# A change to a kernel

A Trainium2 kernel in raw Bass. Each change is traced through the code before it is run; then its result is given, and at the end why.

## The inputs

From the reference program:

~~~python
kernel_name = 'mk_decoder_preln_d2_seqx_r4_845cf4'
~~~

The reference program's inputs, by name, type and shape:

~~~text
x: float32 [8, 112, 512]
ctx_512: float32 [8, 375, 128]
L0_attn_Wq: float32 [512, 2048]
L0_attn_bq: float32 [2048]
L0_attn_Wk: float32 [512, 512]
L0_attn_bk: float32 [512]
L0_attn_Wv: float32 [512, 512]
L0_attn_bv: float32 [512]
L0_attn_Wo: float32 [2048, 512]
L0_attn_bo: float32 [512]
L0_attn_sinks: float32 [32]
L0_xattn_Wq: float32 [2048, 512]
L0_xattn_w_kc_q: float32 [16, 128, 384]
L0_xattn_w_kc_kv: float32 [16, 128, 128]
L0_xattn_W_qr: float32 [16, 384, 64]
L0_xattn_W_kr: float32 [16, 128, 64]
L0_xattn_Wo: float32 [512, 2048]
L0_ffn_w_fc: float32 [2048, 512]
L0_ffn_w_proj: float32 [512, 2048]
L1_attn_Wq: float32 [2048, 512]
L1_attn_Wk: float32 [512, 512]
L1_attn_Wv: float32 [512, 512]
L1_attn_Wo: float32 [512, 2048]
L1_xattn_Wq: float32 [512, 512]
L1_xattn_Wkv_expand: float32 [1024, 128]
L1_xattn_Wout: float32 [512, 512]
L1_ffn_Wg: float32 [2, 512, 8]
L1_ffn_bg: float32 [2, 8]
L1_ffn_Wup: float32 [6, 512, 256]
L1_ffn_bup: float32 [6, 256]
L1_ffn_Wsw: float32 [6, 256, 256]
L1_ffn_bsw: float32 [6, 256]
L1_ffn_Wdn: float32 [6, 256, 512]
L1_ffn_bdn: float32 [6, 512]
L1_ffn_Wsu: float32 [512, 512]
L1_ffn_bsu: float32 [512]
L1_ffn_Wsa: float32 [256, 256]
L1_ffn_bsa: float32 [256]
L1_ffn_Wsd: float32 [512, 512]
L1_ffn_bsd: float32 [512]
~~~

## The kernel

This version passes the check below. Parts that the changes do not touch are left out, as marked.

~~~python
from contextlib import ExitStack
from itertools import islice
import numpy as np
import concourse.bass as bass
from concourse import mybir
F = mybir.dt.float32
R = mybir.dt.float32r
A = mybir.AluOpType
ACT = mybir.ActivationFunctionType
AX = mybir.AxisListType
NB, S, D, L = 8, 112, 512, 375
T = NB * S
P, NT = 128, NB * S // 128
HT = 4 * S
# ... lines 15 to 53 left out
def build(nc, g):
    where, order = stream_plan()
    piece = {}
# ... lines 57 to 61 left out
    with ExitStack() as ctx:
# ... lines 63 to 81 left out
        XT = at("XT", [128, 2, 4, T], R, rXT)
        QO = at("QO", [128, 17, 8, S], F, rQO)
        Kt = at("Kt", [128, 4, T], F, rKV)
        V = at("V", [S, NB, D], F, rKV + 4 * T * 4)
# ... lines 86 to 89 left out
        PS = ctx.enter_context(nc.psum_tensor("PS", [128, 8, 512], F))
# ... lines 91 to 125 left out
        PT = [at(f"PT{i}", [S, 8, S], F, rSCR + 14464 + i * 3584) for i in range(2)]
# ... lines 127 to 191 left out
        def done(sem, *point, by=1):
            count[sem] = count.get(sem, 0) + by
            assert live[0] or (sem, point) not in value, (sem, point)
            value[sem, point] = count[sem]
            return handle(sem), by
        def landed(sem, *point):
            return done(sem, *point, by=16)
        def upon(sem, *point):
            return handle(sem), value[sem, point] if live[0] else 1
# ... lines 201 to 206 left out
        def psv(bank, p0=0, p1=128):
            return PS[p0:p1, bank, 0:HT].rearrange("p (b s) -> p b s", b=4)
        def pairv(bank, p=S):
            return PS[0:p, bank:bank + 2, 0:HT].rearrange("p i (j s) -> p i j s", j=4)
        def mm3(e, out, lh, ll, rh, rl, start, stop):
            e.matmul(out, lh, rh, start=start, stop=False)
            e.matmul(out, lh, rl, start=False, stop=False)
            return e.matmul(out, ll, rh, start=False, stop=stop)
# ... lines 215 to 227 left out
        def slot(k):
            return HL[cut_no[k] % NHL]
# ... lines 230 to 238 left out
        def round_w(e, k):
            n = width(k)
            e.wait_ge(*upon(f"sp_stg{k % NSTG}", k))
            if cut_no[k] >= NHL:
                e.wait_ge(*upon(*freed[cuts[cut_no[k] - NHL]]))
            e.activation(slot(k)[:, 0, 0:n], stg[k % NSTG][:, 0:n], ACT.Copy).then_inc(*done("act_w", k))
        def rest_w(e, k):
            n = width(k)
            e.wait_ge(*upon("act_w", k))
            e.tensor_tensor(slot(k)[:, 1, 0:n], stg[k % NSTG][:, 0:n], slot(k)[:, 0, 0:n].bitcast(F),
                            A.subtract).then_inc(*done(*low_part(k)))
        def has_w(e, k):
            e.wait_ge(*upon(*low_part(k)))
            return slot(k)
# ... lines 253 to 269 left out
        def ln_hi(e, tag, t, bank):
            e.wait_ge(*upon("pe_ln", tag, t))
            e.activation(XTt(0, t), k4(bank), ACT.Copy).then_inc(*done("act_ln", tag, t, "hi"))
# ... lines 273 to 278 left out
        def pe_proj0(e):
# ... lines 280 to 299 left out
            for vh in range(2):
# ... lines 301 to 303 left out
                ln_turn(e, "x", 4 + vh, xn[vh], 4 + vh)
            for u, (kind, i, half) in enumerate(units0):
                w = slot(piece[kind, i][0])
                if u < 2 or (u > 3 and half == 0):
                    has_w(e, piece[kind, i][0])
                if u == 0 or u == 2:
                    e.wait_ge(*upon("dve_ln", "x", 3 + 3 * half, "lo"))
                for ab in range(2):
                    e.wait_ge(*(upon("dve_p0", u - 4, ab) if u > 3 else upon("dve_v0", (2 * u + ab) % 4)))
                    for kc in range(4):
                        o = kc * 256 + 128 * ab
                        last = mm3(e, PS[:, 2 * u % 8 + ab, 0:HT], w[:, 0, o:o + 128], w[:, 1, o:o + 128],
                                   XT[:, 0, kc, half * HT:(half + 1) * HT], XT[:, 1, kc, half * HT:(half + 1) * HT],
                                   kc == 0, kc == 3)
                    last.then_inc(*done("pe_p0", u, ab))
                if half == 1:
                    freed[piece[kind, i][0]] = "pe_p0", u, 1
                if u == 0:
                    ln_turn(e, "x", 6, xn[0], 6)
            for b in (4, 5):
                e.wait_ge(*upon("dve_p0", 18, b - 4))
                for vh in range(2):
                    value0(e, b, vh)
        def value0(e, b, vh):
            k = piece["v0", vh][b // 4]
            w = has_w(e, k) if b % 4 == 0 else slot(k)
            for kc in range(4):
                o = kc * 256
                last = mm3(e, PS[0:S, b, vh * 256:(vh + 1) * 256], XT[:, 0, kc, b * S:(b + 1) * S],
                           XT[:, 1, kc, b * S:(b + 1) * S], w[:, 0, o:o + 256], w[:, 1, o:o + 256], kc == 0, kc == 3)
            last.then_inc(*done("pe_v0", b, vh))
            freed[k] = "pe_v0", b, vh
        def value0_out(e, b):
            e.wait_ge(*upon("pe_v0", b, 1))
            e.tensor_tensor(V[:, b, :], PS[0:S, b, :], bv[:, :], A.add).then_inc(*done("dve_v0", b))
        def act_proj0(e):
# ... lines 340 to 344 left out
            round_w(e, 0)
            ln_hi(e, "x", 1, 5)
            round_w(e, 1)
# ... lines 348 to 351 left out
            round_w(e, 2)
# ... lines 353 to 355 left out
            round_w(e, 3)
# ... lines 357 to 359 left out
            for k in (4, 5, 6):
                round_w(e, k)
            for k in range(7, 15):
                round_w(e, k)
# ... lines 364 to 378 left out
        def dve_proj0(e):
# ... lines 380 to 402 left out
            rest_w(e, 0)
# ... lines 404 to 440 left out
        def pool_proj0(e):
            def sums(u):
# ... lines 443 to 446 left out
                else:
                    outs = [Kt[:, 2 * i + ab, half * HT:(half + 1) * HT].rearrange("p (b s) -> p b s", b=4) for ab in range(2)]
# ... lines 449 to 452 left out
            for k in range(1, 4):
                rest_w(e, k)
            for u in range(3):
                sums(u)
            rest_w(e, 4)
            rest_w(e, 5)
            sums(3)
            rest_w(e, 6)
# ... lines 461 to 465 left out
            for u in range(4, 20):
                sums(u)
                if u % 2:
                    rest_w(e, 7 + (u - 5) // 2)
        U0, W0, U1 = 32, 16, 16
# ... lines 471 to 482 left out
        def pe_att0(e):
            def scores(w):
# ... lines 485 to 493 left out
                for h in range(4):
                    for ab in range(2):
                        for i in range(4):
                            p = slice(32 * i, 32 * i + 32)
                            last = e.matmul(bank0(i)[:, h, 0:S], QO[p, 1 + w, 2 * h + ab, :],
# ... lines 499 to 501 left out
            def less(u):
# ... lines 503 to 506 left out
                last.then_inc(*done("pe_a0", "sub", u))
# ... lines 508 to 513 left out
            def values(u):
# ... lines 515 to 517 left out
                for i in range(2):
                    last = e.matmul(PS[64 * i:64 * i + 64, 6 + u % 2, 0:HT], V[:, b, (kvh + i) * 64:(kvh + i) * 64 + 64],
                                    PT[u % 2][:, 4 * i:4 * i + 4, :], start=True, stop=True)
# ... lines 521 to 543 left out
        def fill_kz(e, stage, b, src, kz):
            for i in range(4):
                p = slice(32 * i, 32 * i + 32)
                last = e.activation(kz[p, :, i, :], src[p, :, b * S:(b + 1) * S], ACT.Copy)
            last.then_inc(*done(stage, "kz", b))
        def act_att0(e):
            def turned(u):
# ... lines 551 to 553 left out
                e.activation(PT[u % 2][:, :, :].rearrange("p (i j) s -> p i j s", i=2), pairv(4),
                             ACT.Copy).then_inc(*done("act_a0", "pt", u))
            def power(u):
# ... lines 557 to 559 left out
                e.wait_ge(*upon("pe_a0", "sub", u))
                e.activation(Sk[k][:, :, :].rearrange("p (i j) s -> p i j s", i=2), unit0(u), ACT.Exp,
                             scale=0.125).then_inc(*done("act_a0", "exp", u))
            def out(u):
                e.wait_ge(*upon("pe_a0", "pv", u))
                g = 4 * (u % 2)
                e.activation(QO[:, u // 2, g:g + 4, :], psv(6 + u % 2), ACT.Copy).then_inc(*done("act_a0", "o", u))
            e.wait_ge(*upon("pe_ln", "x", NT - 1))
            e.activation(one[:, :], C("ident"), ACT.Copy)
            e.activation(maskR[:, :], C("mask0", S), ACT.Copy).then_inc(*done("act_a0", "mask"))
            for w in range(W0 + 2):
# ... lines 571 to 575 left out
                if w in (2, 3):
                    round_w(e, piece["o0", w - 1][0])
# ... lines 578 to 589 left out
        def dve_att0(e):
            def largest(u):
                k = u % 4
                if u > 3:
                    e.wait_ge(*upon("pe_a0", "sub", u - 4))
# ... lines 595 to 614 left out
        def pool_att0(e):
# ... lines 616 to 620 left out
            for w in range(W0 + 1):
# ... lines 622 to 625 left out
                if w in (2, 3):
                    rest_w(e, piece["o0", w - 1][0])
        def o_src(c, n):
            return QO[:, c // 8:16 + c // 8 - 1:2, c % 8, :] if n == 16 else QO[:, 0:15:2, c, :]
        def o_hi(e, tag, c, n=16):
            if tag == "o0":
                e.wait_ge(*upon("act_a0", "o", 28 + c // 4))
            if tag == "o1":
                e.wait_ge(*upon("act_a1", "o", U1 - 2 + c // 8))
            if c > 3:
                e.wait_ge(*upon(f"pe_{tag}", "c", c - 4))
            e.activation(XT[:, 0, c % 4, :].rearrange("p (b s) -> p b s", b=NB), o_src(c, n),
                         ACT.Copy).then_inc(*done(f"act_{tag}", "hi", c))
        def o_lo(e, tag, c, n=16):
            hi = XT[:, 0, c % 4, :].rearrange("p (b s) -> p b s", b=NB)
            e.wait_ge(*upon(f"act_{tag}", "hi", c))
            e.tensor_tensor(XT[:, 1, c % 4, :].rearrange("p (b s) -> p b s", b=NB), o_src(c, n), hi.bitcast(F),
                            A.subtract).then_inc(*done(f"dve_{tag}", "lo", c))
        def o_mm(e, c, n, t, w, o):
            return mm3(e, PS[:, t, :], XT[:, 0, c % 4, t * P:(t + 1) * P], XT[:, 1, c % 4, t * P:(t + 1) * P],
                       w[:, 0, o:o + 512], w[:, 1, o:o + 512], c == 0, c == n - 1)
        def pe_out(e, tag, kind, n, ln, rows, held, skip_last=False, lows=None, beside=None):
            for c in range(n - 4):
                k = piece[kind, c // 2][0]
                w = has_w(e, k) if c % 2 == 0 else slot(k)
# ... lines 651 to 658 left out
            for t in range(NT):
                side = beside(t) if beside else ()
                for c in range(n - 4, n):
                    k = piece[kind, c // 2][0]
                    if t == 0:
                        if c % 2 == 0:
                            has_w(e, k)
                        e.wait_ge(*(lows(c) if lows else upon(f"dve_{tag}", "lo", c)))
                    last = o_mm(e, c, n, t, slot(k), c % 2 * 512)
# ... lines 668 to 675 left out
            for c in (n - 3, n - 1):
                freed[piece[kind, c // 2][0]] = f"pe_{tag}", "t", NT - 1
            if not skip_last:
                ln_turn(e, ln, NT - 1, rows(NT - 1), NT - 1)
        def residual(e, tag, t, bank=None):
# ... lines 681 to 695 left out
        def act_o0(e):
            for c in range(12):
                o_hi(e, "o0", c + 4)
                if c % 2 and c < 10:
                    round_w(e, piece["o0", 0][0] + 3 + c // 2)
# ... lines 701 to 725 left out
        def pool_o0(e):
            for i in range(3, 8):
                rest_w(e, piece["o0", i][0])
# ... lines 729 to 747 left out
        def qx_at(half, h):
            s = 8 * (h // 8) + 4 * half
            return QO[:, s:s + 4, h % 8, :]
        def kbank(half, e_, hp):
            return (5, 6, 7, 1 if hp < 7 else 4)[2 * half + e_]
        def key_query(e, hp, heads=(0, 1)):
            for e_ in heads:
                k = piece["kq", 2 * hp + e_][0]
# ... lines 756 to 768 left out
        def token_query(e, hp):
            k = piece["qx", hp][0]
# ... lines 771 to 786 left out
        def key_query_out(e, hp):
# ... lines 788 to 790 left out
            e.activation(Cf[hp % 2][:, :], PS[:, 0, 0:128], ACT.Copy).then_inc(*done("act_q", "C", hp))
        def token_query_hi(e, hp):
# ... lines 793 to 795 left out
            e.activation(Mhl[hp % 2][:, 0, :, :], PS[:, 2, :].rearrange("p (k c) -> p k c", k=4),
                         ACT.Copy).then_inc(*done("act_q", "M", hp))
# ... lines 798 to 801 left out
        def key_hi(e, hp):
            if hp > 2:
                e.wait_ge(*upon("pe_q", "k", hp - 3, 1, 1))
            k = piece["kq", 2 * hp][0]
            e.wait_ge(*upon(f"sp_stg{k % NSTG}", k))
            e.activation(Krh[hp % 3][:, 0, :], stg[k % NSTG][:, 576:704], ACT.Copy).then_inc(*done("act_q", "K", hp))
        def key_lo(e, hp):
            k = piece["kq", 2 * hp][0]
# ... lines 810 to 812 left out
        def pe_q(e):
# ... lines 814 to 818 left out
            for st in range(2, 10):
# ... lines 820 to 824 left out
                for half in range(2):
                    if hp:
                        e.wait_ge(*upon("dve_q", "qr", hp - 1, half))
                    elif half:
# ... lines 829 to 831 left out
                    for kc in range(4):
                        if hp == 0 and half == 0 and kc == 2:
                            ln_turn(e, "lnx", NT - 1, xn[0], NT - 1)
                        hs = slice(half * HT, (half + 1) * HT)
                        out = PS[:, 3 + half, 0:HT]
                        terms = ((0, 0), (0, 1), (1, 0))
                        for j, (a, c) in enumerate(terms):
                            last = e.matmul(out, Mhl[i][:, a, kc, :], XT[:, c, kc, hs], start=kc == 0 and j == 0,
# ... lines 840 to 848 left out
                for half in range(2):
# ... lines 850 to 856 left out
                    for j, (a, c) in enumerate(((0, 0), (0, 1), (1, 0))):
                        for e_ in range(2):
                            r0 = slice(64 * e_, 64 * e_ + 64)
                            last = e.matmul(PS[:, kbank(half, e_, hp), 0:HT], kr[r0, a, :], qr[r0, c, :], start=j == 0, stop=j == 2)
# ... lines 861 to 865 left out
        def act_q(e):
            for st in range(2, 10):
# ... lines 868 to 872 left out
                if st > 1:
                    hp = st - 2
                    for half in range(2):
# ... lines 876 to 878 left out
                        e.activation(qrh[half][:, 0, :], PS[:, 3 + half, 0:HT], ACT.Copy).then_inc(*done("act_q", "qr", hp, half))
                if st <= 8:
                    token_query_hi(e, st - 1)
                if st > 1:
                    hp = st - 2
                    for half in range(2):
                        h = 2 * hp + 1
                        e.wait_ge(*upon("pe_q", "k", hp, half, 1))
                        e.activation(qx_at(half, h), psv(kbank(half, 1, hp)), ACT.Copy).then_inc(*done("act_q", "o", hp, half))
        def dve_q(e):
            for st in range(2, 10):
                if st < 8:
                    key_lo(e, st)
                if st > 1:
                    hp = st - 2
                    for half in range(2):
                        e.wait_ge(*upon("act_q", "qr", hp, half))
                        e.tensor_tensor(qrh[half][:, 1, :], PS[:, 3 + half, 0:HT], qrh[half][:, 0, :].bitcast(F),
# ... lines 897 to 928 left out
        def pair_of(u):
            return QO[:, 8 * (u // 4 % 2) + u // 8, 2 * (u % 4):2 * (u % 4) + 2, :]
        def query_parts(e, u):
            i = u // 2 % 2
            q = QO[:, 8 * (u // 4 % 2) + u // 8, 4 * i:4 * i + 4, :]
# ... lines 934 to 941 left out
        def pool_x(e):
            for st in range(UX + 1):
# ... lines 944 to 953 left out
                if st in (6, 12, 18):
                    rest_w(e, piece["ox", st // 6 - 1][0])
        def x_scores(e, u):
# ... lines 957 to 962 left out
            for e_ in range(2):
                i, j = u // 2 % 2, 2 * (u % 2) + e_
                last = mm3(e, PS[0:S, bank + e_, 0:L + 1], qxh[i][:, j, :], qxl[i][:, j, :], kxh[b % 2][:, :],
# ... lines 966 to 1008 left out
        def act_x(e):
            for st in range(UX + 3):
                if 0 <= st - 3 < UX:
# ... lines 1012 to 1015 left out
                    e.activation(PX[u % 2][:, :, :, :].rearrange("p e c s -> p e (c s)"), PS[0:125, 4:6, 0:3 * S],
                                 ACT.Copy).then_inc(*done("act_x", "px", u))
# ... lines 1018 to 1026 left out
                if st in (4, 10, 16):
                    round_w(e, piece["ox", st // 6][0])
# ... lines 1029 to 1062 left out
        first_ox = piece["ox", 0][0]
        def ox_batches(c, part):
            return (0, NB) if c > 3 else (6 * part, 6 + 2 * part)
        def ox_src(c, part):
            b0, b1 = ox_batches(c, part)
            return QO[:, 8 * (c // 8) + b0:8 * (c // 8) + b1, c % 8, :]
        def ox_part(hl, c, part):
            b0, b1 = ox_batches(c, part)
            return XT[:, hl, c % 4, :].rearrange("p (b s) -> p b s", b=NB)[:, b0:b1, :]
        def ox_hi(e, c, part=1):
# ... lines 1073 to 1075 left out
            elif part == 0:
                e.wait_ge(*upon("act_mag", 15))
            e.activation(ox_part(0, c, part), ox_src(c, part), ACT.Copy).then_inc(*done("act_ox", "hi", c, part))
# ... lines 1079 to 1084 left out
        def value_of(e, j):
            k = first_ox + j
            w = has_w(e, k)
            if j == 2:
                e.wait_ge(*upon("dve_x", "o", UX - 1))
            elif j > 2:
                e.wait_ge(*upon("dve_ox", "v", j - 1))
            mm3(e, value_bank(j), w[:, 0, 0:128], w[:, 1, 0:128], w[:, 0, 128:640], w[:, 1, 128:640], True,
                True).then_inc(*done("pe_ox", "v", j))
            freed[k] = "pe_ox", "v", j
        def value_hi(e, j):
# ... lines 1096 to 1098 left out
            e.activation(VX[j % 4][:, 0, :], value_bank(j), ACT.Copy).then_inc(*done("act_ox", "v", j))
# ... lines 1100 to 1171 left out
        def quant_hi(e, t):
            e.wait_ge(*upon("pe_fq", t))
            e.activation(XTt(0, t), k4(q_bank(t)), ACT.Copy).then_inc(*done("act_fq", "hi", t))
# ... lines 1175 to 1181 left out
        def pe_ox(e):
            def product(c, t):
                s = slice(t * P, (t + 1) * P)
                return mm3(e, PS[:, t, :], XT[:, 0, c % 4, s], XT[:, 1, c % 4, s], VX[c % 4][:, 0, :], VX[c % 4][:, 1, :], c == 0,
# ... lines 1186 to 1219 left out
        def act_ox(e):
            round_w(e, first_ox + 3)
            for c in range(OX):
                if c < OX - 3:
                    round_w(e, first_ox + c + 4)
# ... lines 1225 to 1249 left out
        def pool_ox(e):
            for c in range(OX - 2):
                rest_w(e, first_ox + c + 3)
# ... lines 1253 to 1261 left out
        def pe_ffn(e):
            def turn(t, c4):
# ... lines 1264 to 1267 left out
                elif t == 0:
# ... lines 1269 to 1285 left out
            for st in range(NT + 2):
                f, p, r = at_step(st)
                for n in range(4):
                    if f is not None:
                        if n == 0:
                            e.wait_ge(*upon("dve_fq", "lo", f))
                        elif st == 0 and n in (1, 3):
# ... lines 1293 to 1295 left out
                        for kc in range(4):
                            for hl in range(2):
                                last = e.matmul(PS[:, n, :], XT[:, hl, kc, f * P:(f + 1) * P], w_rows(ter, 0, 4 * kc + n),
# ... lines 1299 to 1312 left out
        def act_ffn(e):
            def split(t, c4):
# ... lines 1315 to 1317 left out
                e.activation(YT[c4][:, 0, :, :], k4(4 + c4 % 3), ACT.Copy).then_inc(*done("act_f", "hi", t, c4))
            for st in range(NT + 2):
# ... lines 1320 to 1345 left out
                if st in (4, 5):
                    round_w(e, first_ox + OX + st - 3)
# ... lines 1348 to 1406 left out
        def pool_ffn(e):
            for t in range(NT):
# ... lines 1409 to 1413 left out
                if t in (4, 5):
                    rest_w(e, first_ox + OX + t - 3)
# ... lines 1416 to 1418 left out
        ends1 = {u: piece[kind, i][0] for u, (kind, i, e_, h) in enumerate(units1)}
        ends1 = {k: u for u, k in ends1.items()}
        ended1 = {u: k for k, u in ends1.items()}
        def project(e, w, col, half, bank):
            for kc in range(4):
                o = kc * 256 + col
                last = mm3(e, PS[:, bank, 0:HT], w[:, 0, o:o + 128], w[:, 1, o:o + 128],
                           XT[:, 0, kc, half * HT:(half + 1) * HT], XT[:, 1, kc, half * HT:(half + 1) * HT], kc == 0, kc == 3)
            return last
        def unit1(e, u):
            kind, i, e_, half = units1[u]
            k = piece[kind, i][0]
            if e_ == 0 and (u < 4 or u > 7 and half == 0):
                has_w(e, k)
            if u == 0:
                e.wait_ge(*upon("act_f", "g", NT - 1, 3))
                e.wait_ge(*upon("dve_ln", "lnf", 3, "lo"))
            if u > 7:
                e.wait_ge(*upon("dve_p1", u - 8))
            project(e, slot(k), 128 * e_, half, u % 8).then_inc(*done("pe_p1", u))
            if u in ended1:
                freed[k] = "pe_p1", u
        def pe_proj1(e):
            for u in range(2, len(units1)):
                if u == 3:
                    ln_turn(e, "lnf", NT - 1, xn[0], 7)
# ... lines 1445 to 1470 stand in the diff
                u0, u1 = [rt[u % 2][:, j, :].rearrange("p (b s) -> p b s", b=4) for j in range(2)]
                bank = u % 8
                if u > 1:
                    e.wait_ge(*upon("pool_p1", u - 2))
                e.wait_ge(*upon("pe_p1", u))
                e.tensor_tensor(u0, psv(bank), b4(C("cos1")), A.mult)
                e.tensor_tensor(u1[0:64], psv(bank, 64, 128), b4(C("sin1")[64:128]), A.mult)
                e.tensor_tensor(u1[64:128], psv(bank, 0, 64), b4(C("sin1")[0:64]), A.mult).then_inc(*done("dve_p1", u))
        def pool_proj1(e):
            for u, (kind, i, e_, half) in enumerate(units1):
                u0, u1 = [rt[u % 2][:, j, :].rearrange("p (b s) -> p b s", b=4) for j in range(2)]
                if kind == "q1":
                    h = 2 * i + e_
                    out = q_at(half, h // 8, h % 8)
                else:
                    out = Kt[:, 2 * i + e_, half * HT:(half + 1) * HT].rearrange("p (b s) -> p b s", b=4)
                e.wait_ge(*upon("dve_p1", u))
# ... lines 1488 to 1498 stand in the diff
                    if st > 1:
                        e.wait_ge(*upon("dve_a1", "sub", st - 2))
                    for i in range(2):
                        for j in range(4):
# ... lines 1503 to 1518 stand in the diff
            e.wait_ge(*upon(f"pool_{tag}", "p", u))
            if u:
                e.wait_ge(*upon(f"act_{tag}", "pt", u - 1))
            for h in range(8):
                last = tr(e, PS[0:S, 4 + h // 4, (h % 4) * S:(h % 4 + 1) * S], Sb[u % 4][:, h, :], S)
            last.then_inc(*done(f"pe_{tag}", "tr", u))
        def turned8(e, tag, u):
            if u > 1:
                e.wait_ge(*upon(f"pe_{tag}", "pv", u - 2))
            e.wait_ge(*upon(f"pe_{tag}", "tr", u))
            e.activation(PT[u % 2][:, :, :].rearrange("p (i j) s -> p i j s", i=2), pairv(4),
                         ACT.Copy).then_inc(*done(f"act_{tag}", "pt", u))
        def sum8(e, tag, u):
            k = u % 4
            e.wait_ge(*upon(f"act_{tag}", "exp", u))
            e.tensor_reduce(sm[:, k, :], Sb[k][:, :, :], AX.X, A.add).then_inc(*done(f"dve_{tag}", "sum", u))
            e.wait_ge(*upon(f"dve_{tag}", "sum", u))
            e.reciprocal(rc[:, k, :], sm[:, k, :]).then_inc(*done(f"dve_{tag}", "rc", u))
        def share8(e, tag, u):
            k = u % 4
            e.wait_ge(*upon(f"dve_{tag}", "rc", u))
            e.tensor_tensor(Sb[k][:, :, :], Sb[k][:, :, :], b8(rc[:, k, :]), A.mult).then_inc(*done(f"pool_{tag}", "p", u))
        def act_att1(e):
            for st in range(U1 + 4):
                if 0 <= st - 3 < U1:
                    turned8(e, "a1", st - 3)
                if st < U1:
# ... lines 1546 to 1555 stand in the diff
            for c in range(1, 4):
                o_hi(e, "o1", c)
        def dve_att1(e):
            for st in range(U1 + 1):
                if st < U1:
                    k, bank = st % 4, 2 * (st % 2)
                    sb4 = Sb[k][:, :, :].rearrange("p (i j) s -> p i j s", i=2)
                    e.wait_ge(*upon("pe_a1", "sc", st))
                    e.tensor_reduce(mx[:, k, :], pairv(bank), AX.X, A.max).then_inc(*done("dve_a1", "max", st))
                    if st > 3:
                        e.wait_ge(*upon("pe_a1", "tr", st - 4))
                    e.wait_ge(*upon("dve_a1", "max", st))
                    for i in range(2):
                        last = e.tensor_tensor(sb4[:, i], psv(bank + i, 0, S), b8(mx[:, k, 4 * i:4 * i + 4], 4), A.subtract)
                    last.then_inc(*done("dve_a1", "sub", st))
                if st:
                    sum8(e, "a1", st - 1)
            for c in range(4):
                o_lo(e, "o1", c)
# ... lines 1575 to 1581 stand in the diff
            for c in range(12):
                o_hi(e, "o1", c + 4)
                if c % 2 and c < 11:
                    round_w(e, o1 + c // 2 + 3)
                if c == 6:
                    e.wait_ge(*upon("sp_kc"))
                    e.wait_ge(*upon("pe_a1", "pv", U1 - 1))
                    e.activation(KC[:, 0, :, :], kc_[:, :, :], ACT.Copy).then_inc(*done("act_o1", "kc"))
            k = piece["kv2", 0][0]
            e.wait_ge(*upon("dve_o1", "lo", 15))
            e.wait_ge(*upon(f"sp_stg{k % NSTG}", k))
            e.activation(W2[:, 0, :], stg[k % NSTG][:, :], ACT.Copy).then_inc(*done("act_kv2"))
            for t in range(NT):
                if t == NT - 1:
                    round_w(e, o1 + 10)
                ln_root(e, "ln2", t)
                if t:
                    ln_hi(e, "ln2", t - 1, t - 1)
                if t == 1:
                    round_w(e, o1 + 9)
        def dve_o1(e):
            for c in range(12):
                o_lo(e, "o1", c + 4)
                if c == 6:
                    e.wait_ge(*upon("act_o1", "kc"))
                    e.tensor_tensor(KC[:, 1, :, :], kc_[:, :, :], KC[:, 0, :, :].bitcast(F), A.subtract).then_inc(*done("dve_o1", "kc"))
            for t in range(NT):
                residual(e, "o1", t)
# ... lines 1610 to 1612 left out
        def pool_o1(e):
            o1 = piece["o1", 0][0]
            for k in range(o1 + 3, o1 + 8):
                rest_w(e, k)
            k = piece["kv2", 0][0]
# ... lines 1618 to 1620 left out
            for k in range(o1 + 9, o1 + 11):
                rest_w(e, k)
        def query2(e, u, bank):
            half, i, e_ = u // 4, u // 2 % 2, u % 2
            k = piece["q2", i][0]
            if half == 0 and e_ == 0:
                has_w(e, k)
            project(e, slot(k), 128 * e_, half, bank).then_inc(*done("pe_q2", "q", u))
            if half and e_:
                freed[k] = "pe_q2", "q", u
        def query2_out(e, u, bank):
            half, i, e_ = u // 4, u // 2 % 2, u % 2
            e.wait_ge(*upon("pe_q2", "q", u))
            e.activation(Q2[:, 4 * half:4 * half + 4, 2 * i + e_, :], psv(bank), ACT.Copy).then_inc(*done("act_q2", u))
        def key2(e, c, half, bank):
            mm3(e, PS[:, bank, 0:HT], W2[:, 0, c * 128:(c + 1) * 128], W2[:, 1, c * 128:(c + 1) * 128],
                KC[:, 0, 4 * half:4 * half + 4, :], KC[:, 1, 4 * half:4 * half + 4, :], True, True).then_inc(*done("pe_q2", "k", c, half))
        def value2(e, b, bank):
            mm3(e, PS[0:S, bank, :], KC[:, 0, b, :], KC[:, 1, b, :], W2[:, 0, 512:1024], W2[:, 1, 512:1024], True,
# ... lines 1640 to 1659 left out
        def act_q2(e):
            for c in range(4):
                e.wait_ge(*upon("pe_q2", "k", c, 0))
                e.activation(K2[:, c, 0:HT], PS[:, K_BANK[c], 0:HT], ACT.Copy).then_inc(*done("act_q2", "k", c))
# ... lines 1664 to 1676 left out
        def pe_att2(e):
            def scores(w):
                for i in range(4):
                    if w:
                        e.wait_ge(*upon("act_a2", "exp", 2 * w - 2 + i // 2))
                    e.matmul(PS[0:S, i, 0:HT], one[0:S, 0:S], maskR[:, :].unsqueeze(1).to_broadcast([S, 4, S]), start=True,
# ... lines 1683 to 1690 left out
            def less(u):
                e.wait_ge(*upon("dve_a2", "mx", u))
                for i in range(2):
                    last = e.matmul(PS[0:S, 2 * (u % 2) + i, 0:HT], one[0:S, 0:S], r4(nmr[:, u % 4, 4 * i:4 * i + 4], S),
                                    start=False, stop=True, skip_group_check=True)
                last.then_inc(*done("pe_a2", "sub", u))
            def values(w):
                e.wait_ge(*upon("act_a2", "pt", 2 * w + 1))
                e.wait_ge(*(upon("dve_a2", "lo", w - 1) if w else upon("dve_ln", "ln2", NT - 1, "lo")))
                for c in range(4):
                    for i in range(4):
                        last = e.matmul(PS[32 * i:32 * i + 32, 6, c * S:(c + 1) * S],
                                        V2[:, w, 128 * c + 32 * i:128 * c + 32 * i + 32], PT[i // 2][:, 4 * (i % 2) + c, :],
                                        start=True, stop=True)
                last.then_inc(*done("pe_a2", "pv", w))
            def ahead(w):
# ... lines 1707 to 1713 left out
                elif 4 < w < 8:
                    e.wait_ge(*upon("dve_q2", "v", w - 1))
                    output2(e, w - 5, FILL)
            def between(w):
# ... lines 1718 to 1720 left out
                elif w == 4:
                    e.wait_ge(*upon("dve_q2", "v", 3))
                    value2(e, 4, FILL)
                elif w < 8:
# ... lines 1725 to 1768 left out
        def parts2(hl, w):
            return XT[:, hl, :, w * S:(w + 1) * S]
        def act_att2(e):
            def power(u):
                if u > 3:
                    e.wait_ge(*upon("pe_a2", "tr", u - 4))
                e.wait_ge(*upon("pe_a2", "sub", u))
                e.activation(Sb[u % 4][:, :, :].rearrange("p (i j) s -> p i j s", i=2), pairv(2 * (u % 2)), ACT.Exp,
                             scale=float(np.float32(1.0) / np.sqrt(np.float32(32.0)))).then_inc(*done("act_a2", "exp", u))
            def turned(u):
# ... lines 1779 to 1781 left out
                e.activation(PT[u % 2][:, :, :].rearrange("p (i j) s -> p i j s", i=2), pairv(4),
                             ACT.Copy).then_inc(*done("act_a2", "pt", u))
            def hi(w):
                e.wait_ge(*upon("pe_a2", "pv", w))
                e.activation(parts2(0, w), psv(6), ACT.Copy).then_inc(*done("act_a2", "hi", w))
            e.wait_ge(*upon("pe_ln", "ln2", NT - 1))
            e.activation(maskR[:, :], C("mask1", S), ACT.Copy).then_inc(*done("act_a2", "mask"))
            for w in range(NB + 2):
# ... lines 1790 to 1807 left out
                if w in (1, 3):
                    round_w(e, piece["o2", w // 2][0])
                if w == NB - 1:
                    round_w(e, first_up)
                if w == NB:
                    root2(e, 3)
        def dve_att2(e):
            def largest(u):
                k = u % 4
                e.wait_ge(*upon("pe_a2", "sc", u // 2, 2 * (u % 2) + 1))
                e.tensor_reduce(nmr[:, k, :], pairv(2 * (u % 2)), AX.X, A.max, negate=True).then_inc(*done("dve_a2", "mx", u))
            for w in range(NB + 2):
# ... lines 1820 to 1837 left out
                if w < 4:
                    e.wait_ge(*upon("pe_q2", "k", w, 1))
                    e.tensor_copy(K2[:, w, HT:2 * HT], PS[:, FILL, 0:HT]).then_inc(*done("dve_q2", "k", w, 1))
                elif w < 8:
# ... lines 1842 to 1854 left out
        def pool_att2(e):
            for w in range(NB + 1):
# ... lines 1857 to 1860 left out
                if w in (1, 3):
                    rest_w(e, piece["o2", w // 2][0])
                if w == NB:
                    rest_w(e, first_up)
        def output2(e, t, bank):
            for c in range(4):
                k = piece["o2", c // 2][0]
                if t == 0 and c % 2 == 0:
                    has_w(e, k)
                s, o = slice(t * P, (t + 1) * P), c % 2 * 512
                last = mm3(e, PS[:, bank, :], XT[:, 0, c, s], XT[:, 1, c, s], slot(k)[:, 0, o:o + 512], slot(k)[:, 1, o:o + 512],
                           c == 0, c == 3)
            last.then_inc(*done("pe_o2", "t", t))
            if t == NT - 1:
                for i in range(2):
                    freed[piece["o2", i][0]] = "pe_o2", "t", t
# ... lines 1877 to 1904 left out
        def act_o2(e):
            root2(e, 4)
            for t in range(2, NT - 1):
# ... lines 1908 to 1910 left out
                if t == 3:
                    for k in (1, 2):
                        round_w(e, first_up + k)
# ... lines 1914 to 1924 left out
        def pool_o2(e):
            for k in (1, 2):
                rest_w(e, first_up + k)
# ... lines 1928 to 1935 left out
        def half_of(ap, h):
            return ap[..., h * HT:(h + 1) * HT]
        def sums(G, t):
            return (x if G > 7 else ACC)[:, t, :]
        def pe_moe(e):
            def up(G, h):
                k = up_piece(G)
                w = has_w(e, k) if h == 0 else slot(k)
                for ch in range(2):
                    if G:
                        e.wait_ge(*upon("dve_m", "pr", G - 1, h, ch))
                    for kc in range(4):
                        o = kc * 256 + ch * 128
                        last = mm3(e, PS[:, 2 * h + ch, 0:HT], w[:, 0, o:o + 128], w[:, 1, o:o + 128], half_of(XT[:, 0, kc, :], h),
                                   half_of(XT[:, 1, kc, :], h), kc == 0, kc == 3)
                    last.then_inc(*done("pe_m", "up", G, h, ch))
                freed[k] = "pe_m", "up", G, 1, 1
            def sw(G, h):
                k = sw_piece(G)
                w = has_w(e, k) if h == 0 else slot(k)
                e.wait_ge(*upon("dve_m", "h", G, h, 1))
                for ch in range(2):
                    if G or h:
                        e.wait_ge(*upon("act_m", "silu", G if h else G - 1, 1 - h, ch))
                    for kc in range(2):
                        o = kc * 256 + ch * 128
                        last = mm3(e, PS[:, 4 + ch, 0:HT], w[:, 0, o:o + 128], w[:, 1, o:o + 128], half_of(Hh[:, 0, kc, :], h),
# ... lines 1963 to 1965 left out
            def dn(G, tiles):
                k = dn_piece(G)
                w = has_w(e, k) if 0 in tiles else slot(k)
                for t in tiles:
# ... lines 1970 to 1974 left out
                    elif G % 8:
# ... lines 1976 to 1980 left out
                    for ch in range(2):
                        last = mm3(e, PS[:, 6 + t % 2, :], Ph[G % 2][:, 0, ch, s], Ph[G % 2][:, 1, ch, s],
# ... lines 1983 to 1990 left out
            def logits(it, half):
# ... lines 1992 to 1995 left out
                for c in range(2):
                    for kc in range(4):
                        o = it * 32 + kc * 8
                        last = e.matmul(PS[32 * kc:32 * kc + 8, 6 + half, 0:HT], M("wg")[:, o:o + 8],
                                        half_of(XT[:, c, kc, :], half).bitcast(F), start=c == 0, stop=c == 1)
# ... lines 2001 to 2052 left out
        def act_moe(e):
            def up(G, h):
                n = EXPERTS[G % 8]
                for ch in range(2):
# ... lines 2057 to 2059 left out
                    e.activation(half_of(Hh[:, 0, ch, :], h), PS[:, 2 * h + ch, 0:HT], ACT.Identity,
                                 bias=M("bup")[:, 2 * n + ch:2 * n + ch + 1], scale=1.0).then_inc(*done("act_m", "h", G, h, ch))
            def sw(G, h):
                n = EXPERTS[G % 8]
                for ch in range(2):
                    e.wait_ge(*upon("pe_m", "sw", G, h, ch))
                    e.activation(GG[h][:, ch, :], PS[:, 4 + ch, 0:HT], ACT.Silu, bias=M("bsw")[:, 2 * n + ch:2 * n + ch + 1],
                                 scale=1.0).then_inc(*done("act_m", "silu", G, h, ch))
                for ch in range(2):
# ... lines 2069 to 2071 left out
                    e.activation(half_of(Ph[G % 2][:, 0, ch, :], h), PR[h][:, ch, :], ACT.Copy).then_inc(*done("act_m", "p", G, h, ch))
            def next_w(k):
                if k + 3 < len(order):
                    round_w(e, k + 3)
            def hi(t):
                e.wait_ge(*upon("pe_ln", "lnm", t))
                e.activation(XTt(0, t), k4(4 + t % 2), ACT.Copy).then_inc(*done("act_ln", "lnm", t, "hi"))
            for G in range(16):
# ... lines 2080 to 2084 left out
                if G % 8 == 2:
                    for j in range(2):
                        n = (4, 3)[j] * P
                        e.wait_ge(*upon("pe_g", "wT", G // 8, j))
                        e.activation(wT[:, j * 512:j * 512 + n], PS[0:24, 6 + j, 0:n], ACT.Copy).then_inc(*done("act_g", "wT", G // 8, j))
                up(G, 1)
                if G == 0:
                    e.wait_ge(*upon("sp_again", 1))
                    e.activation(bias3[:, :], M("bdn", 24), ACT.Copy).then_inc(*done("act_g", "bias"))
                next_w(up_piece(G))
                sw(G, 0)
                if G % 8 == 0:
                    for half in range(2):
                        e.wait_ge(*upon("pe_g", "rows", G // 8, half))
                        e.activation(lg[:, half, :], PS[:, 6 + half, 0:HT], ACT.Copy).then_inc(*done("act_g", "rows", G // 8, half))
                sw(G, 1)
                next_w(sw_piece(G))
                if G % 8 == 1:
                    e.wait_ge(*upon("dve_g", "gw", G // 8))
                    e.activation(gw3[:, :, 0:8], gw[:, :, :], ACT.Copy).then_inc(*done("act_g", "first", G // 8))
                if G % 8:
                    next_w(dn_piece(G - 1))
                if G % 8 == 1:
                    e.wait_ge(*upon("pool_g", "rest", G // 8))
                    e.activation(gw3[:, :, 16:24], gw[:, :, :], ACT.Copy).then_inc(*done("act_g", "again", G // 8))
                if G % 8:
                    pass
                else:
                    e.wait_ge(*upon("dve_g", "sub", G // 8))
# ... lines 2114 to 2119 left out
        def dve_moe(e):
            def gate(it, part):
# ... lines 2122 to 2160 left out
                e.tensor_tensor(gw[:, :, :], gt[:, :, :], gs[:, :, 0:1].to_broadcast([P, NT, 8]), A.subtract).then_inc(*done("dve_g", "sub", it))
                e.tensor_tensor(c1[:, :, :, :], gj, gi, A.is_gt).then_inc(*done("dve_g", "gr", it))
                e.tensor_tensor(c2[:, :, :, :], gj, gi, A.is_equal).then_inc(*done("dve_g", "eq", it))
            def up(G, h):
                n = EXPERTS[G % 8]
                for ch in range(2):
                    e.wait_ge(*upon("act_m", "h", G, h, ch))
                    e.scalar_tensor_tensor(out=half_of(Hh[:, 1, ch, :], h), in0=PS[:, 2 * h + ch, 0:HT],
                                           scalar=M("bup")[:, 2 * n + ch:2 * n + ch + 1], in1=half_of(Hh[:, 0, ch, :], h).bitcast(F),
                                           op0=A.add, op1=A.subtract).then_inc(*done("dve_m", "h", G, h, ch))
            def product(G, h):
                n = EXPERTS[G % 8]
                for ch in range(2):
                    e.wait_ge(*upon("act_m", "silu", G, h, ch))
                    e.scalar_tensor_tensor(out=PR[h][:, ch, :], in0=PS[:, 2 * h + ch, 0:HT],
# ... lines 2176 to 2244 left out
        def pool_moe(e):
            def next_w(k):
                if k + 3 < len(order):
                    rest_w(e, k + 3)
# ... lines 2249 to 2264 left out
        def sync(e):
# ... lines 2266 to 2333 left out
            kc = piece["o1", 6][0]
            for k in range(first_ox + 18, kc):
                load(e, k)
            e.wait_ge(*upon("pe_a1", "pv", U1 - 1))
# ... lines 2338 to 2413 left out
def lay_out(I):
    f = np.float32
    where, _ = stream_plan()
    st = np.zeros((len(where), 128, PW), f)
# ... lines 2418 to 2449 left out
    q1, k1, v1 = I["L1_attn_Wq"].T, I["L1_attn_Wk"].T, I["L1_attn_Wv"].T
    o1 = I["L1_attn_Wo"].T.reshape(16, 128, 512)
    for i in range(8):
        put("q1", i, kmajor(q1[:, 256 * i:256 * i + 256]))
        put("o1", i, o1[2 * i:2 * i + 2].transpose(1, 0, 2).reshape(128, 1024))
    for i in range(2):
        put("k1", i, kmajor(k1[:, 256 * i:256 * i + 256]))
        put("v1", i, kmajor(v1[:, 256 * i:256 * i + 256]))
# ... lines 2458 to 2505 left out
~~~

## The check

Each version is built for the chip and then run in the instruction-level simulator with its race detector on. The run must end, and the outputs must be finite and agree with the reference within bounds. A version can fail by a data race, a semaphore race, a deadlock, NaN or inf, wrong values, a read of memory that it has not written, or a refusal by the build. The simulator fills memory that was never written with NaN and refuses most reads of bytes that still belong to an earlier tile.

## Change 1, to the kernel above

~~~diff
--- before.py
+++ after.py
@@ -1445,26 +1445,35 @@
                 if u == 4:
                     e.wait_ge(*upon("dve_ln", "lnf", NT - 1, "lo"))
                 unit1(e, u)
-            for vh in range(2):
-                k = piece["v1", vh][0]
-                w = has_w(e, k)
-                for b in range(NB):
-                    e.wait_ge(*(upon("act_v1", 0, b) if vh else upon("dve_p1", 32 + b)))
-                    for kc in range(4):
-                        o = kc * 256
-                        last = mm3(e, PS[0:S, b, 0:256], XT[:, 0, kc, b * S:(b + 1) * S], XT[:, 1, kc, b * S:(b + 1) * S],
-                                   w[:, 0, o:o + 256], w[:, 1, o:o + 256], kc == 0, kc == 3)
-                    last.then_inc(*done("pe_v1", vh, b))
+            for b in range(NB):
+                e.wait_ge(*upon("dve_p1", 32 + b))
+                product_v1(e, 0, b)
+            for b in range(4):
+                product_v1(e, 1, b)
+        def product_v1(e, vh, b):
+            k = piece["v1", vh][0]
+            w = has_w(e, k) if b == 0 else slot(k)
+            if vh:
+                e.wait_ge(*upon("act_v1", 0, b))
+            for kc in range(4):
+                o = kc * 256
+                last = mm3(e, PS[0:S, b, 0:256], XT[:, 0, kc, b * S:(b + 1) * S], XT[:, 1, kc, b * S:(b + 1) * S],
+                           w[:, 0, o:o + 256], w[:, 1, o:o + 256], kc == 0, kc == 3)
+            last.then_inc(*done("pe_v1", vh, b))
+            if b == 7:
                 freed[k] = "pe_v1", vh, 7
+        def copy_v1(e, vh, b):
+            e.wait_ge(*upon("pe_v1", vh, b))
+            e.activation(V[:, b, vh * 256:(vh + 1) * 256], PS[0:S, b, 0:256], ACT.Copy).then_inc(*done("act_v1", vh, b))
         def act_proj1(e):
             ln_hi(e, "lnf", NT - 1, 7)
             for k in range(piece["q1", 3][0], piece["o1", 1][0]):
                 round_w(e, k)
-            for vh in range(2):
-                for b in range(NB):
-                    e.wait_ge(*upon("pe_v1", vh, b))
-                    e.activation(V[:, b, vh * 256:(vh + 1) * 256], PS[0:S, b, 0:256], ACT.Copy).then_inc(*done("act_v1", vh, b))
-                round_w(e, piece["o1", 1 + vh][0])
+            for b in range(NB):
+                copy_v1(e, 0, b)
+            round_w(e, piece["o1", 1][0])
+            for b in range(4):
+                copy_v1(e, 1, b)
         def dve_proj1(e):
             ln_lo(e, "lnf", NT - 1, 7)
             for u in range(len(units1)):
@@ -1488,11 +1497,12 @@
                 e.tensor_tensor(out, u0, u1, A.add).then_inc(*done("pool_p1", u))
                 if u in ended1:
                     rest_w(e, ended1[u] + 3)
-            for vh in range(2):
-                rest_w(e, piece["o1", 1 + vh][0])
+            rest_w(e, piece["o1", 1][0])
+        def bank1(u):
+            return 2 if u in (12, 14) else 6
         def pe_att1(e):
             e.wait_ge(*upon("pool_p1", len(units1) - 1))
-            e.wait_ge(*upon("act_v1", 1, 7))
+            e.wait_ge(*upon("act_v1", 1, 3))
             for st in range(U1 + 4):
                 if st < U1:
                     b, s, bank = st // 2, st % 2, 2 * (st % 2)
@@ -1503,16 +1513,28 @@
                             last = e.matmul(PS[0:S, bank + i, j * S:(j + 1) * S], QO[:, 1 + st, 4 * i + j, :],
                                             Kt[:, 2 * s + i, b * S:(b + 1) * S], start=True, stop=True)
                     last.then_inc(*done("pe_a1", "sc", st))
+                if 0 < st < 4:
+                    product_v1(e, 1, 3 + st)
+                if st == 3:
+                    e.wait_ge(*upon("act_v1", 1, 5))
                 if 0 <= st - 3 < U1:
                     turn8(e, "a1", st - 3)
+                if st == 3:
+                    product_v1(e, 1, 7)
                 if 0 <= st - 4 < U1:
                     u = st - 4
                     e.wait_ge(*upon("act_a1", "pt", u))
-                    if u:
+                    if u > 12:
+                        e.wait_ge(*upon("act_a1", "o", u - 2))
+                    elif u == 12:
+                        e.wait_ge(*upon("dve_a1", "sub", U1 - 1))
+                    elif u:
                         e.wait_ge(*upon("act_a1", "o", u - 1))
+                    else:
+                        e.wait_ge(*upon("act_v1", 1, 7))
                     for i in range(2):
                         gk = 2 * (u % 2) + i
-                        last = e.matmul(PS[:, 6 + i, 0:HT], V[:, u // 2, gk * 128:gk * 128 + 128], PT[u % 2][:, 4 * i:4 * i + 4, :],
+                        last = e.matmul(PS[:, bank1(u) + i, 0:HT], V[:, u // 2, gk * 128:gk * 128 + 128], PT[u % 2][:, 4 * i:4 * i + 4, :],
                                         start=True, stop=True)
                     last.then_inc(*done("pe_a1", "pv", u))
         def turn8(e, tag, u):
@@ -1546,10 +1568,16 @@
                     k = st % 4
                     e.wait_ge(*upon("dve_a1", "sub", st))
                     e.activation(Sb[k][:, :, :], Sb[k][:, :, :], ACT.Exp, scale=128.0 ** -0.5).then_inc(*done("act_a1", "exp", st))
+                if 0 < st < 4:
+                    copy_v1(e, 1, 3 + st)
+                if st == 3:
+                    copy_v1(e, 1, 7)
+                if st == 7:
+                    round_w(e, piece["o1", 2][0])
                 if 0 <= st - 4 < U1:
                     u = st - 4
                     e.wait_ge(*upon("pe_a1", "pv", u))
-                    e.activation(QO[:, u, :, :].rearrange("p (i j) s -> p i j s", i=2), pairv(6, 128),
+                    e.activation(QO[:, u, :, :].rearrange("p (i j) s -> p i j s", i=2), pairv(bank1(u), 128),
                                  ACT.Copy).then_inc(*done("act_a1", "o", u))
                 if st == U1 + 2:
                     o_hi(e, "o1", 0)
@@ -1575,7 +1603,10 @@
         def pool_att1(e):
             for u in range(U1):
                 share8(e, "a1", u)
+                if u == 7:
+                    rest_w(e, piece["o1", 2][0])
         def pe_o1(e):
+            e.wait_ge(*upon("act_a1", "o", U1 - 2))
             pe_out(e, "o1", "o1", 16, "ln2", std_rows, upon("act_a1", "o", U1 - 1), skip_last=True)
         def act_o1(e):
             o1 = piece["o1", 0][0]
~~~

### Trace

1. Hunks in order.
 - `pe_proj1`: the v1 loop becomes `product_v1`. PE does half 0 for b 0..7, then half 1 for b 0..3 only, in PS bank b. `copy_v1` is new. `act_proj1` copies 8+4 blocks and rounds only o1[1].
 - `pool_proj1`: rest of o1[1] only. `bank1(u)` is new. `pe_att1` now waits for act_v1 (1,3).
 - `pe_att1` loop: products (1,4..7) move to st 1..3, with new waits on act_v1. PV goes to banks 2,3 for u 12 and 14, else 6,7, with new "o" waits.
 - `act_att1`: copies (1,4..7), round of o1[2] at st 7, output read through `bank1`.
 - `pool_att1`: rest of o1[2] after u 7. `pe_o1`: a wait on "o" 14.

2. Projection products. For vh 0, the wait on dve_p1 32+b frees bank b, since unit 32+b used bank u%8 = b. For vh 1, `e.wait_ge(*upon("act_v1", 0, b))` orders the overwrite after ACT's copy. `has_w` is taken at b == 0 for each vh; for vh 1 that is still in `pe_proj1`, so the deferred b 4..7 read a slot already awaited by the same engine. The values of act_v1 grow on ACT in the order (0,0..7), (1,0..3), (1,4..7): 1..8, 9..12, 13..16. One engine increments, so each threshold has one meaning.

3. Do the first scores hit unread v1 data? Scores st 0 write banks 0,1 and st 1 banks 2,3. The wait on act_v1 (1,3), value 12, covers the copies of banks 0..3. ScalarE is strict FIFO per the Trainium skill's PSUM page, and the increments hang on the copies themselves. Closed for banks 0..3.

4. Banks 4..7 during the first trips. PE st 1: scores, product 4 in bank 4. St 2: product 5 in bank 5. St 3: product 6 in bank 6, wait for act_v1 (1,5), then `turn8` u 0 into banks 4,5, then product 7 in bank 7. St 4: scores, turn8 u 1, PV u 0 into banks 6,7 after `e.wait_ge(*upon("act_v1", 1, 7))`. Each overwrite therefore follows its copy. Concurrent pairs sit in different banks: ACT reading bank 4 while PE writes 5, ACT reading 6 while PE writes 7, DVE reading 0..3. The PSUM page of the Trainium skill makes bank × quadrant the collision unit, so these are apart.

5. Can ACT and PE block each other there? ACT st 1: exp 1 needs dve sub 1, hence scores 1, issued before product 4; then copy 4. ACT st 2: exp 2, copy 5. PE at st 3 needs copy 5, whose ACT predecessors need only scores 2 and product 5. ACT st 3 starts with `turned8` u 0, needing tr 0, which PE issues after copy 5 and pool p 0; p 0 needs exp 0 and DVE's sum at st 1. Then exp 3, copy 6, copy 7; product 7 comes after tr 0 with only an old wait. PE st 4 needs pt 0 and copy 7, both from ACT st 3. No cycle.

6. V and its readers. Half 1 columns 256:512 of V[:, 4..7] are written late, but PV u 0 already waits for act_v1 16, so every later V read follows all of the writes. The late products read XT; its next printed writer is `o_hi` c 0 at ACT st 18, waiting on "o" 14, itself behind PV 14 and so behind product 7 on PE, whose matmuls complete in order.

7. Weight slots. freed for v1[1] is now set at product (1,7). The round of o1[2] moved to ACT st 7, after copy (1,7), and carries `e.wait_ge(*upon(*freed[...]))`, so a slot shared with v1[1] is not overwritten early. NHL is in left-out lines; the +3 lookahead fits three slots, and o1[1] then follows v1[0], still freed at (0,7) before its round. The act_w order stays ascending: o1[1], o1[2], then o1+3 in `act_o1`. Pool likewise: o1[1], o1[2] after share8 7, then o1+3.

8. Does Pool stall? `rest_w` at u 7 needs act_w of o1[2], which ACT reaches at st 7 after exp 7; share8 7 needs exp 7 too. ACT st 7's `turned8` u 4 needs tr 4, hence p 4, earlier on Pool. The load of o1[2] sits before SP's wait for pv 15, so that staging wait does not depend on the end of attention. Closed.

9. PV bank switch.
 - u 1..11 wait o u−1, banks 6,7.
 - u 12 goes to banks 2,3, last used by scores 15 and read in place by DVE max and sub; the wait is for sub 15.
 - u 13 in banks 6,7 waits o 11; the last reader there is output 11.
 - u 14 in banks 2,3 waits o 12.
 - u 15 in banks 6,7 waits o 13.
 ACT reads through the same `bank1(u)`: `pairv(2, 128)` is shape [128, 2, 4, 112], like bank 6.

 Is sub 15 reachable when PE stands at st 16? It needs sc 15, tr 11 (PE st 14), and before it sum 13, needing exp 13 from ACT st 13, whose output is u 9. All lie behind PE's position. PT[u%2] is still guarded by `turned8`'s wait for pv u−2.

10. Into `pe_o1`. Output products use PS bank t, 0..7. Banks 0,1 were last read by DVE sub 14, before sub 15 which PE awaited. Banks 2,3 hold PV 14 until output 14, covered by the new wait. Banks 4,5 were read by pt 15, which PV 15 awaited. Banks 6,7 depend on `held` = "o" 15, used in left-out lines, with the same point and banks as before. ACT reaches output 14 at st 18, needing only PV 14; no cycle.

11. Legality: fp32 PSUM reads by ACT, PE output columns 0:448 and 0:256 each within one bank, start flag on each first matmul, one group per bank at a time. No new buffer. `bank1` and `product_v1` are bound in `build` before the bodies run, in the same style as their neighbours.

12. No fault stands. The riskiest new access is PV 12 into banks 2,3 while DVE may still be reading scores 15; `e.wait_ge(*upon("dve_a1", "sub", U1 - 1))` closes it. The hand-off of those banks to the output projection is closed by the wait on "o" U1 − 2. The residue of doubt is aliasing in unprinted layout lines. The forecast is a pass.

Verdict before the run: it passes the check (chance of passing: 88 in 100).

### Result

The version passed the check. It also gave the right result on a Trainium2 chip.

## Why change 1 passed

A near version failed with a data race:

~~~text
PsumBankConflict: PSUM bank conflict (core 0): PE WRITE(PS) and the earlier Activation READ(PS) both use PSUM bank 2, partitions 0-31, and nothing orders them: the earlier instruction is Activation instruction #690 and engine PE is only synchronized with Activation instructions through #689.
Prior Instruction I-12481 : ACT Activation wait:S[pe_a1]>=48 out=[dt.float32@QO_51_set+13440:[[15232, 128], [1, 896]]] in=[dt.float32@PS_set+1024:[[4096, 128], [512, 2], [1, 448]], 0, 1, 0] func=ActivationFunctionType.Copy  update:S[act_a1]++1
[cut]
~~~

From that version to this one:

~~~diff
--- before.py
+++ after.py
@@ -1500,5 +1500,5 @@
             rest_w(e, piece["o1", 1][0])
         def bank1(u):
-            return 2 if u in (13, 15) else 6
+            return 2 if u in (12, 14) else 6
         def pe_att1(e):
             e.wait_ge(*upon("pool_p1", len(units1) - 1))
@@ -1525,7 +1525,7 @@
                     u = st - 4
                     e.wait_ge(*upon("act_a1", "pt", u))
-                    if u > 13:
+                    if u > 12:
                         e.wait_ge(*upon("act_a1", "o", u - 2))
-                    elif u == 13:
+                    elif u == 12:
                         e.wait_ge(*upon("dve_a1", "sub", U1 - 1))
                     elif u:
@@ -1607,4 +1607,5 @@
                     rest_w(e, piece["o1", 2][0])
         def pe_o1(e):
+            e.wait_ge(*upon("act_a1", "o", U1 - 2))
             pe_out(e, "o1", "o1", 16, "ln2", std_rows, upon("act_a1", "o", U1 - 1), skip_last=True)
         def act_o1(e):
~~~

The easiest place to break is the hand-off of PS banks 2 and 3. `return 2 if u in (12, 14) else 6` lends the score banks to PV, and `pe_out` then writes `PS[:, t, :]` for all seven tiles (`NT` is 8 × 112 // 128 = 7).

Entry is safe because PV 12 waits for `upon("dve_a1", "sub", U1 - 1)`, the last reader of scores 15. Later PVs wait for output u − 2, the previous reader of their pair. Exit is safe because output 14 is the last read of banks 2 and 3, and `pe_o1` begins with `e.wait_ge(*upon("act_a1", "o", U1 - 2))`.

The near version used `(13, 15)` and had no such wait. Its message names an Activation read at `PS_set+1024`, which is bank 2 at 512 floats a bank. It writes `QO_51_set+13440`, 15 × 896, so it is output 15. PE was synchronized only through #689, and the read is #690. The `held` wait on output 15 therefore did not precede PE's write of bank 2; it likely guards only later tiles, as its use is left out. Here output 15 reads banks 6 and 7, as in the kernel before the change.

The rule, from the message and the PSUM page, is that two engines on one bank and quadrant need an order.

The trace in hindsight. One detail is false: step 10 gives the output products banks 0..7, but `NT` is 7, so they use banks 0 to 6; its conclusion is not affected. Step 10 decided it, with step 9: banks 2 and 3 hold PV 14 until output 14, and the new wait on "o" 14 covers that. The near run confirms that this hand-off was the real risk. Steps 3 to 5 and 9 recount correctly: act_v1 reaches 12 at (1,3) and 16 at (1,7), and sub 15 needs tr 11 from PE st 14.

Step 7 rested on a guess of three weight slots, and step 10 took the use of `held` for banks 6 and 7 from left-out lines. The pass settles both for the simulator, along with the doubt about aliasing in step 12; the chip run separately gave the right result.

To carry over. When a late attention product borrows PSUM banks that the next phase overwrites, check that the last read of each borrowed bank is awaited before that phase's first write there. A wait that serves other banks may come too late.
